# A change to a kernel

A Trainium2 kernel in raw Bass for eight cores. Each change is traced through the code before it is run; then its result is given, and at the end why.

## The inputs

From the reference program:

~~~python
kernel_name = 'mk_sandwich_d1_jaxref_2048_9138f5'
~~~

The reference program's inputs, by name, type and shape, before any split over the cores:

~~~text
L0_attn_hidden_states: float32 [4, 2048, 2048]
L0_attn_wq_a: float32 [2048, 64]
L0_attn_q_a_norm_w: float32 [64]
L0_attn_wq_b: float32 [64, 2048]
L0_attn_wkv_a: float32 [2048, 128]
L0_attn_kv_a_norm_w: float32 [64]
L0_attn_wkv_b: float32 [64, 2048]
L0_attn_wo: float32 [1024, 2048]
L0_ffn_W: float32 [2048, 2048]
L0_ffn_b: float32 [2048]
L0_ffn_lora_A: float32 [8, 16, 2048]
L0_ffn_lora_B: float32 [8, 2048, 16]
L0_ffn_gate_w: float32 [8, 2048]
L0_ffn_gate_b: float32 [8]
~~~

## The kernel

This version passes the check below. Parts that the changes do not touch are left out, as marked.

~~~python
import contextlib
import math
import numpy as np
import concourse.bass as bass
import concourse.mybir as mybir
from concourse.bass_utils import run_bass_kernel_spmd
F32 = mybir.dt.float32
BF16 = mybir.dt.bfloat16
AF = mybir.ActivationFunctionType
ALU = mybir.AluOpType
AX = mybir.AxisListType
D = 2048
SEQ = 2048
NB = 4
NH = 16
RT_F = 16
RT_O = 8
NQ = 1024
NE = 6
LAG = 3
NX = 5
SCALE = 128.0 ** -0.5
EPS_LN = 1e-5
EPS_RMS = 1e-6
GR = 4
NXT = 6
X_USES = []
for _rt in range(RT_F):
    if _rt >= GR and _rt % GR == 2:
        X_USES.append(("R", _rt // GR - 1))
    if _rt >= GR and _rt % GR == 3:
        X_USES += [("V", GR * (_rt // GR - 1) + i, half) for i in (0, 1) for half in (0, 1)]
    if _rt >= 2 * GR and _rt % GR == 0:
        X_USES += [("V", GR * (_rt // GR - 2) + i, half) for i in (2, 3) for half in (0, 1)]
X_USES += [("V", RT_F - 2 * GR + i, half) for i in (2, 3) for half in (0, 1)]
X_USES.append(("R", RT_F // GR - 1))
N_XA = len(X_USES)
X_USES += [("V", RT_F - GR + i, half) for i in range(GR) for half in (0, 1)]
X_AT = {use: k for k, use in enumerate(X_USES)}
def _yarn_cos_sin(seq_len=SEQ, dim=64):
    ROPE_BASE, FACTOR = 10000.0, 40.0
    BETA_FAST, BETA_SLOW = 32.0, 1.0
    ORIG_MAX, MSCALE = 4096, 0.707
    def mscale(scale, m=1.0):
        if scale <= 1:
            return 1.0
        return 0.1 * m * math.log(scale) + 1.0
    exponents = np.arange(0, dim, 2, dtype=np.float64) / dim
    freq_extra = 1.0 / ROPE_BASE ** exponents
    freq_inter = 1.0 / (FACTOR * ROPE_BASE ** exponents)
    def corr_dim(num_rot):
        return dim * math.log(ORIG_MAX / (num_rot * 2 * math.pi)) / (2 * math.log(ROPE_BASE))
# ... lines 53 to 67 left out
_PERM = np.arange(64).reshape(32, 2).T.reshape(64).copy()
_PERM_ROT = _PERM[(np.arange(64) + 32) % 64].copy()
class Ev:
    def __init__(self, st, nc, name):
        self.sem = st.enter_context(nc.semaphore(name))
        self.n = 0
    def after(self, inst):
        inst.then_inc(self.sem, 1)
        self.n += 1
        return self.n
class Stretch:
    def __init__(self, nc, at, end):
        self.nc, self.at, self.end = nc, at, end
    def take(self, name, shape, dt=BF16):
        size = int(np.prod(shape[1:])) * (4 if dt == F32 else 2)
        t = self.nc.alloc_sbuf_tensor_at(name, shape, dt, offset=self.at)
        self.at += -(-size // 32) * 32
        assert self.at <= self.end, (name, self.at, self.end)
        return t
SB_LO, SB_HI = 16512, 229344
def build_full():
    nc = bass.Bass("TRN2", target_bir_lowering=False)
    def din(name, shape):
        return nc.dram_tensor(name, shape, F32, kind="ExternalInput").ap()
# ... lines 92 to 108 left out
    out_d = nc.dram_tensor("out", [NQ, D], F32, kind="ExternalOutput").ap()
    with contextlib.ExitStack() as ST:
        E = ST.enter_context
        def sem(name):
            return E(nc.semaphore(name))
        always = Stretch(nc, SB_LO, SB_HI)
        ident_b = always.take("ident_b", [128, 128])
        ones_b = always.take("ones_b", [128, 128])
        ones_f = always.take("ones_f", [128, 1])
# ... lines 118 to 134 left out
        QX = [amem.take(f"QX{i}", [128, NQ]) for i in range(2)]
# ... lines 136 to 139 left out
        u_s = amem.take("u_s", [64, 512], F32)
        t_s = amem.take("t_s", [64, 512], F32)
        wmem = Stretch(nc, amem.at, SB_HI)
        d0 = wmem.at
        woL = [wmem.take(f"woL{p}", [128, NQ]) for p in range(8)]
        wo_b = wmem.take("wo_b", [128, 8 * D])
        Wt_sb = [wmem.take(f"Wt{t}", [128, D]) for t in range(RT_F)]
        agw_b = wmem.take("agw_b", [128, RT_F * 136])
        bcat_b = wmem.take("bcat_b", [128, D])
        one = Stretch(nc, d0, SB_HI)
        wkvbv_b = one.take("wkvbv_b", [64, NH * 64])
        sq = one.take("sq", [128, 512], F32)
        rs = one.take("rs", [128, 512], F32)
        blk_f = one.take("blk_f", [128, 128], F32)
        wqnt_b = one.take("wqnt_b", [64, NH * 64])
        wknt_b = one.take("wknt_b", [64, NH * 64])
        wqkva_b = one.take("wqkva_b", [128, RT_F * 256])
        st6 = [one.take(f"st6{i}", [128, 24], F32) for i in range(2)]
        mv = [one.take(f"mv{i}", [128, 2], F32) for i in range(2)]
        rstd = [one.take(f"rstd{i}", [128, 1], F32) for i in range(2)]
        xtmp = [one.take(f"xtmp{i}", [128, D], F32) for i in range(NXT)]
        lnb = [one.take(f"lnb{i}", [128, D]) for i in range(3)]
        slab = [one.take(f"slab{i}", [128, RT_F * 512]) for i in range(2)]
        two = Stretch(nc, a0, b0)
        xr = [two.take(f"xr{i}", [128, D], F32) for i in range(2)]
        three = Stretch(nc, b0, d0)
        xr += [three.take(f"xr{i}", [128, D], F32) for i in range(2, NX)]
        ln2b = [three.take(f"ln2b{i}", [128, D]) for i in range(2)]
        lnT2 = [three.take(f"lnT2_{i}", [128, D]) for i in range(2)]
        st6b = [three.take(f"st6b{i}", [128, 24], F32) for i in range(2)]
        st6c = [three.take(f"st6c{i}", [128, 24], F32) for i in range(2)]
        st6f = [three.take(f"st6f{i}", [128, 24], F32) for i in range(2)]
        mvb = [three.take(f"mvb{i}", [128, 2], F32) for i in range(2)]
        mvc = [three.take(f"mvc{i}", [128, 2], F32) for i in range(2)]
        mvf = [three.take(f"mvf{i}", [128, 2], F32) for i in range(2)]
        rstdb = [three.take(f"rstdb{i}", [128, 1], F32) for i in range(2)]
        rstdc = [three.take(f"rstdc{i}", [128, 1], F32) for i in range(2)]
        rstdf = [three.take(f"rstdf{i}", [128, 1], F32) for i in range(2)]
        nbw = three.take("nbw", [128, RT_O], F32)
        nbf = [three.take(f"nbf{i}", [128, 1], F32) for i in range(2)]
        nbo = [three.take(f"nbo{i}", [128, 1], F32) for i in range(2)]
# ... lines 181 to 192 left out
        psP = [PS1.enter_context(nc.psum_tensor(f"psP{i}", [128, 1024], F32)) for i in range(2)]
        psA = PS1.enter_context(nc.psum_tensor("psA", [128, 512], F32))
        psB = PS1.enter_context(nc.psum_tensor("psB", [128, 512], F32))
        psX = [PS1.enter_context(nc.psum_tensor(f"psX{i}", [128, 512], F32)) for i in range(2)]
        PS1.close()
        PS2 = contextlib.ExitStack()
        psS = [PS2.enter_context(nc.psum_tensor(f"psS{i}", [128, 1024], F32)) for i in range(2)]
        psO = [PS2.enter_context(nc.psum_tensor(f"psO{i}", [128, 512], F32)) for i in range(3)]
        psPr = PS2.enter_context(nc.psum_tensor("psPr", [128, 512], F32))
        PS2.close()
        psW = E(nc.psum_tensor("psW", [128, 2048], F32))
        psF = E(nc.psum_tensor("psF", [128, 2048], F32))
        d_small, d_rope, d_wq = sem("d_small"), sem("d_rope"), sem("d_wq")
        d_wqk, d_wkvbv, d_ident = sem("d_wqk"), sem("d_wkvbv"), sem("d_ident")
        d_rows, d_wqkva = sem("d_rows"), sem("d_wqkva")
        d_x = [sem(f"d_x{i}") for i in range(NXT)]
        d_wo, d_agw, d_bcat = sem("d_wo"), sem("d_agw"), sem("d_bcat")
        d_wt = [sem(f"d_wt{t}") for t in range(RT_F)]
        d_xr = [sem(f"d_xr{i}") for i in range(NX)]
        d_out = [sem(f"d_out{i}") for i in range(NX)]
        d_last = sem("d_last")
        p_eps, p_V1, p_blk = sem("p_eps"), sem("p_V1"), sem("p_blk")
        v_wq, v_stat, x_ln = sem("v_wq"), sem("v_stat"), sem("x_ln")
        a_lnrs, a_rstd, a_sq, a_lns, a_rs = sem("a_lnrs"), sem("a_rstd"), sem("a_sq"), sem("a_lns"), sem("a_rs")
        t_T, a_slab = sem("t_T"), sem("a_slab")
        t_PA, t_PB, t_X, x_X = sem("t_PA"), sem("t_PB"), sem("t_X"), sem("x_X")
        v_kp, v_ct, v_VL = sem("v_kp"), sem("v_ct"), sem("v_VL")
        p_row = sem("p_row")
        t_wqk, v_wqk, p_one, v_den = sem("t_wqk"), sem("v_wqk"), sem("p_one"), sem("v_den")
        v_den0 = sem("v_den0")
        t_S, t_O, t_Qa, t_Qb = sem("t_S"), sem("t_O"), sem("t_Qa"), sem("t_Qb")
        t_den, t_BC, a_exp = sem("t_den"), sem("t_BC"), sem("a_exp")
        v_qa, v_qx, v_oev, v_rec, v_wol = sem("v_qa"), sem("v_qx"), sem("v_oev"), sem("v_rec"), sem("v_wol")
        t_W, v_mvb, a_rb, v_x1 = sem("t_W"), sem("v_mvb"), sem("a_rb"), sem("v_x1")
        v_mvc, a_rc, v_ln2 = sem("v_mvc"), sem("a_rc"), sem("v_ln2")
        t_T2, a_T2, t_A, a_A = sem("t_T2"), sem("a_T2"), sem("t_A"), sem("a_A")
        v_e2, a_e2, v_xaw, t_XT, a_xaT = sem("v_e2"), sem("a_e2"), sem("v_xaw"), sem("t_XT"), sem("a_xaT")
        t_F, v_mvf, a_rf, v_nbo, v_y, a_out = sem("t_F"), sem("v_mvf"), sem("a_rf"), sem("v_nbo"), sem("v_y"), sem("a_out")
        vs = Ev(ST, nc, "v_self")
        as_ = Ev(ST, nc, "a_self")
        blk = E(nc.Block())
        @blk.sync
        def _sync(sp):
            for dst, src in ((qnw_b, qnw_d), (kvnw_b, kvnw_d), (gateb_b, gateb_d)):
                sp.dma_start(out=dst[:, :], in_=src[:, :]).then_inc(d_small, 16)
            for rt in range(RT_F):
                if rt >= NXT:
                    sp.wait_ge(x_ln, rt - NXT + 1)
                sp.dma_start(out=xtmp[rt % NXT][:, :],
                             in_=x_full[rt * 128:(rt + 1) * 128, :]).then_inc(d_x[rt % NXT], 16)
            sp.wait_ge(v_qx, 2 * NH)
            for q in range(NX):
                if q == 2:
                    sp.wait_ge(t_S, NH * RT_F)
                    sp.wait_ge(t_O, 2 * NH)
                sp.dma_start(out=xr[q][:, :],
                             in_=x_full[q * 128:(q + 1) * 128, :]).then_inc(d_xr[q], 16)
            for q in range(RT_O - 1):
                sp.wait_ge(a_out, q + 1)
                sp.dma_start(out=out_d[q * 128:(q + 1) * 128, :],
                             in_=xr[q % NX][:, :]).then_inc(d_out[q % NX], 16)
                if q + NX < RT_O:
                    sp.wait_ge(d_out[q % NX], 16 * (q // NX + 1))
                    sp.dma_start(out=xr[q % NX][:, :],
                                 in_=x_full[(q + NX) * 128:(q + NX + 1) * 128, :]).then_inc(d_xr[q % NX], 16)
            for c in range(4):
                sp.wait_ge(a_out, RT_O + c)
                sp.dma_start(out=out_d[(RT_O - 1) * 128:RT_O * 128, c * 512:(c + 1) * 512],
                             in_=xr[(RT_O - 1) % NX][:, c * 512:(c + 1) * 512]).then_inc(d_last, 16)
            for i in range(NX):
                sp.wait_ge(d_out[i], 16 * len(range(i, RT_O - 1, NX)))
            sp.wait_ge(d_last, 64)
        @blk.gpsimd
        def _pool(pl):
            pl.dma_start(out=ident_b[:, :], in_=ident_d[:, :]).then_inc(d_ident, 16)
            pl.dma_start(out=wqkva_b[:, :].rearrange("p (t c) -> p t c", c=256),
                         in_=wqkva_d.rearrange("(t p) c -> p t c", p=128)).then_inc(d_wqkva, 16)
# ... lines 270 to 290 left out
            pl.memset(wqbaug_b[0:64, NH * 192:], 0.0).then_inc(p_one, 1)
            pl.wait_ge(p_one, 4)
            for rt in range(RT_F):
                pl.memset(Vsb[rt][:, :].rearrange("p (h c) -> p h c", c=65)[:, :, 64:65],
                          1.0).then_inc(p_V1, 1)
            pl.memset(ones_b[:, :], 1.0).then_inc(p_row, 1)
            pl.memset(brow_b[:, :], 0.0).then_inc(p_row, 1)
            pl.wait_ge(p_row, 2)
            pl.dma_start(out=brow_b[0:1, :], in_=brow_d[:, :]).then_inc(d_rows, 16)
            pl.wait_ge(t_PB, RT_F // GR)
            pl.dma_start(out=wo_b[:, :].rearrange("p (t c) -> p t c", c=D),
                         in_=wo_d.rearrange("(t p) c -> p t c", p=128)).then_inc(d_wo, 16)
            for t in range(RT_F):
                pl.dma_start(out=Wt_sb[t][:, :],
                             in_=wt_d[t * 128:(t + 1) * 128, :]).then_inc(d_wt[t], 16)
            pl.dma_start(out=agw_b[:, :].rearrange("p (t c) -> p t c", c=136),
                         in_=agw_d.rearrange("(t p) c -> p t c", p=128)).then_inc(d_agw, 16)
            pl.dma_start(out=bcat_b[:, :], in_=bcat_d[:, :]).then_inc(d_bcat, 16)
        @blk.tensor
        def _tensor(te):
            def transposes(rt):
                te.wait_ge(x_ln, rt + 1)
                for half in range(2):
                    if rt >= 1:
                        te.wait_ge(a_slab, 2 * (rt - 1) + half + 1)
                    for t in range(8):
                        tt = half * 8 + t
                        mm = te.matmul(psP[half][:, t * 128:(t + 1) * 128],
                                       lnb[rt % 3][:, tt * 128:(tt + 1) * 128], ident_b[:, :],
                                       start=True, stop=True)
                    mm.then_inc(t_T, 1)
            def project(g):
                if g == 0:
                    te.wait_ge(d_wqkva, 16)
                te.wait_ge(a_slab, 2 * GR * (g + 1))
                if g >= 1:
                    te.wait_ge(a_sq, g)
                    te.wait_ge(v_ct, g)
                for ps, c, done in ((psA, 0, t_PA), (psB, 128, t_PB)):
                    for t in range(RT_F):
                        mm = te.matmul(ps[:, :], wqkva_b[:, t * 256 + c:t * 256 + c + 128],
                                       slab[g % 2][:, t * 512:(t + 1) * 512], start=(t == 0),
                                       stop=(t == RT_F - 1), skip_group_check=True)
                    mm.then_inc(done, 1)
            def wait_x(k):
                if 2 <= k < N_XA + 2:
                    te.wait_ge(x_X, k - 1)
                elif k >= N_XA + 2:
                    te.wait_ge(v_VL, k - 1 - N_XA)
            def squares(g):
                k = X_AT["R", g]
                if g == 0:
                    te.wait_ge(p_blk, 3)
                te.wait_ge(a_sq, g + 1)
                wait_x(k)
                te.matmul(psX[k % 2][:, :], blk_f[:, :], sq[:, :], start=True,
                          stop=True).then_inc(t_X, 1)
            def values(rt):
                if rt == 0:
                    te.wait_ge(d_wkvbv, 16)
                te.wait_ge(v_ct, rt // GR + 1)
                for half in range(2):
                    k = X_AT["V", rt, half]
                    wait_x(k)
                    te.matmul(psX[k % 2][:, :], cT[0:64, rt * 128:(rt + 1) * 128],
                              wkvbv_b[:, half * 512:(half + 1) * 512], start=True,
                              stop=True).then_inc(t_X, 1)
            def merge_qk():
                te.wait_ge(d_wqk, 32)
                for h in range(NH):
                    mm = te.matmul(psP[0][0:64, h * 64:(h + 1) * 64], wqnt_b[:, h * 64:(h + 1) * 64],
                                   wknt_b[:, h * 64:(h + 1) * 64], start=True, stop=True)
                mm.then_inc(t_wqk, 1)
            te.wait_ge(d_ident, 16)
            for rt in range(RT_F):
                transposes(rt)
                if rt >= 2 * GR and rt % GR == 0:
                    values(rt - 2 * GR + 2)
                    values(rt - 2 * GR + 3)
                if rt >= GR and rt % GR == 0:
                    project(rt // GR - 1)
                if rt >= GR and rt % GR == 2:
                    squares(rt // GR - 1)
                if rt >= GR and rt % GR == 3:
                    values(rt // GR * GR - GR)
                    values(rt // GR * GR - GR + 1)
            values(RT_F - GR - 2)
            values(RT_F - GR - 1)
            te.wait_ge(a_slab, 2 * RT_F)
            merge_qk()
            te.wait_ge(v_wq, 1)
            te.wait_ge(v_wqk, 1)
            te.wait_ge(p_one, 4)
            te.wait_ge(v_ct, RT_O // GR)
            for c in range(2):
                te.matmul(psP[c][:, 0:512], wqbaug_b[:, 0:128], rqT[:, c * 512:(c + 1) * 512],
                          start=True, stop=True).then_inc(t_Qa, 1)
                te.matmul(psP[c][:, 512:1024], wqbaug_b[:, 128:256], rqT[:, c * 512:(c + 1) * 512],
                          start=True, stop=True).then_inc(t_Qb, 1)
            project(RT_F // GR - 1)
            squares(RT_F // GR - 1)
            def query_a(h, c):
                mm = te.matmul(psPr[:, :], wqbaug_b[:, h * 192:h * 192 + 128],
                               rqT[:, c * 512:(c + 1) * 512], start=True, stop=True)
                if c == 1:
                    mm._wait_ge(v_qx, 2 * h + 1)
                elif h == 1:
                    mm._wait_ge(v_VL, 2 * GR)
                elif h >= 3:
                    mm._wait_ge(v_wol, 2 * (h - 2))
                elif h == 2:
                    mm._wait_ge(v_qx, 4)
                mm.then_inc(t_Qa, 1)
            def query_b(h, c):
                te.matmul(psPr[:, :], wqbaug_b[:, h * 192 + 128:h * 192 + 256],
                          rqT[:, c * 512:(c + 1) * 512], start=True,
                          stop=True).then_inc(t_Qb, 1)._wait_ge(v_qa, 2 * h + c + 1)
            def den_flip(h):
                te.wait_ge(v_den, 2 * h + 2)
                if h + 2 < NH:
                    te.wait_ge(v_qx, 2 * (h + 2) + 2)
                else:
                    te.wait_ge(v_wol, 2 * h)
                for c in range(8):
                    mm = te.matmul(psPr[:, c:c + 1], den_b[:, c * 128:(c + 1) * 128],
                                   ones_f[:, 0:1], start=True, stop=True)
                mm.then_inc(t_den, 1)
            def rec_spread(h, half):
                if half == 0:
                    te.wait_ge(v_rec, h + 1)
                else:
                    te.wait_ge(v_wol, 2 * h + 1)
                for c in range(4):
                    mm = te.matmul(psPr[:, c * 128:(c + 1) * 128],
                                   bass.AP(recT_b, 4 * half + c, [[8, 128], [0, 128]]),
                                   ident_b[:, :], start=True, stop=True)
                mm.then_inc(t_BC, 1)
            def scores(g):
                h, kt = divmod(g, RT_F)
                if kt == 0:
                    te.wait_ge(v_qx, 2 * h + 2)
                for c in range(2):
                    mm = te.matmul(psS[g % 2][:, c * 512:(c + 1) * 512],
                                   cT[:, kt * 128:(kt + 1) * 128],
                                   QX[h % 2][:, c * 512:(c + 1) * 512], start=True, stop=True)
                    if c == 0 and g >= 2:
                        mm._wait_ge(a_exp, g - 1)
                mm.then_inc(t_S, 1)
            def attend(g):
                h, kt = divmod(g, RT_F)
                for c in range(2):
                    i = 2 * h + c
                    mm = te.matmul(psO[i % 3][0:65, :], Vsb[kt][:, h * 65:(h + 1) * 65],
                                   eS[g % NE][:, c * 512:(c + 1) * 512], start=(kt == 0),
                                   stop=(kt == RT_F - 1), skip_group_check=True)
                    if kt == 0 and i >= 3:
                        mm._wait_ge(v_oev, i - 2)
                    if kt == RT_F - 1:
                        mm.then_inc(t_O, 1)
# ... lines 450 to 454 left out
            for g in range(NH * RT_F):
                h, kt = divmod(g, RT_F)
                scores(g)
                if g >= LAG:
                    attend(g - LAG)
                if h == 0 and kt in (0, 2, 3, 5):
                    values(RT_F - GR + (0, 2, 3, 5).index(kt))
                if h == 0 and kt == 11:
                    te.wait_ge(v_VL, 2 * GR)
                if h + 1 < NH:
# ... lines 465 to 482 left out
            def project_part(q, ps, c, pairs):
                for p in pairs:
                    mm = te.matmul(ps[:, c * 512:(c + 1) * 512], woL[p][:, q * 128:(q + 1) * 128],
                                   wo_b[:, p * D + c * 512:p * D + (c + 1) * 512],
                                   start=(p == 0), stop=(p == 7), skip_group_check=True)
                return mm
            def project_out(q, ps):
                for c in range(4):
                    project_part(q, ps, c, range(8)).then_inc(t_W, 1)
            def flip2(q):
                te.wait_ge(v_ln2, q + 1)
                te.wait_ge(v_x1, q + 1)
                for bi in range(4):
                    for t in range(4):
                        tt = bi * 4 + t
                        mm = te.matmul(psW[:, tt * 128:(tt + 1) * 128],
                                       ln2b[q % 2][:, tt * 128:(tt + 1) * 128], ident_b[:, :],
                                       start=True, stop=True)
                    mm.then_inc(t_T2, 1)
            def gate(q):
                for t in range(RT_F):
                    if t % 4 == 0:
                        te.wait_ge(a_T2, 4 * q + t // 4 + 1)
                    mm = te.matmul(psW[:, 0:136], lnT2[q % 2][:, t * 128:(t + 1) * 128],
                                   agw_b[:, t * 136:(t + 1) * 136], start=(t == 0),
                                   stop=(t == RT_F - 1), skip_group_check=True)
                mm.then_inc(t_A, 1)
            def feed(q, c):
                for t in range(RT_F):
                    if q == 0 and c == 0:
                        te.wait_ge(d_wt[t], 16)
                    te.matmul(psF[:, c * 512:(c + 1) * 512], lnT2[q % 2][:, t * 128:(t + 1) * 128],
                              Wt_sb[t][:, c * 512:(c + 1) * 512], start=(t == 0), stop=False,
                              skip_group_check=True)
            def flip_xa(q):
                te.wait_ge(v_xaw, q + 1)
                te.matmul(psF[:, 1536:1664], xaw[q % 2][:, :], ident_b[:, :], start=True,
                          stop=True).then_inc(t_XT, 1)
            def feed_end(q, c):
                te.matmul(psF[:, c * 512:(c + 1) * 512], xaT[q % 2][:, :],
                          bcat_b[:, c * 512:(c + 1) * 512], start=False, stop=False,
                          skip_group_check=True)
                te.matmul(psF[:, c * 512:(c + 1) * 512], ones_b[:, :],
                          brow_b[:, c * 512:(c + 1) * 512], start=False, stop=True,
                          skip_group_check=True).then_inc(t_F, 1)
            te.wait_ge(d_wo, 16)
            te.wait_ge(v_wol, 2 * (NH - 2))
# ... lines 530 to 559 left out
                    flip2(q + 1)
                feed(q, 3)
                feed_end(q, 3)
                if q + 1 < RT_O:
                    gate(q + 1)
                if q + 2 < RT_O:
                    te.wait_ge(a_A, q + 2)
                    project_out(q + 2, psW)
        @blk.scalar
        def _scalar(ac):
            def inv_std(rt):
                i2 = rt % 2
                ac.wait_ge(v_stat, rt + 1)
                if rt >= 2:
                    ac.wait_ge(x_ln, rt - 1)
                ac.activation(rstd[i2][:, :], mv[i2][:, 1:2], AF.Ln,
                              bias=eps_b[:, 0:1]).then_inc(a_lnrs, 1)
                ac.wait_ge(a_lnrs, rt + 1)
                ac.activation(rstd[i2][:, :], rstd[i2][:, :], AF.Exp,
                              scale=-0.5).then_inc(a_rstd, 1)
            def slab_out(rt):
                for half in range(2):
                    ac.wait_ge(t_T, 2 * rt + half + 1)
                    if rt >= 2 * GR and half == 0:
                        ac.wait_ge(t_PB, rt // GR - 1)
                    ac.activation(
                        slab[rt // GR % 2][:, :].rearrange("p (t r) -> p t r", r=512)[
                            :, half * 8:(half + 1) * 8, rt % GR * 128:(rt % GR + 1) * 128],
                        psP[half][:, :].rearrange("p (t r) -> p t r", r=128),
                        AF.Identity).then_inc(a_slab, 1)
            def square(g):
                own = g < RT_O // GR
                ac.wait_ge(t_PA, g + 1)
                if g >= 1:
                    ac.wait_ge(t_X, X_AT["R", g - 1] + 1)
                mm = ac.activation(sq[0:64, :], psA[0:64, :], AF.Square)
                if own:
                    ac.wait_ge(t_PB, g + 1)
                    mm = ac.activation(sq[64:128, :], psB[0:64, :], AF.Square)
                mm.then_inc(a_sq, 1)
            def inv_rms(g):
                k = X_AT["R", g]
                n = 128 if g < RT_O // GR else 64
                ac.wait_ge(t_X, k + 1)
                if g >= 1:
                    ac.wait_ge(v_ct, g)
                ac.activation(rs[0:n, :], psX[k % 2][0:n, :], AF.Ln, scale=1.0 / 64.0,
                              bias=eps_r[0:n, 0:1]).then_inc(x_X, 1)
                ac.wait_ge(x_X, k + 1)
                ac.activation(rs[0:n, :], rs[0:n, :], AF.Exp, scale=-0.5).then_inc(a_rs, 1)
            def values_out(rt):
                for half in range(2):
                    k = X_AT["V", rt, half]
                    ac.wait_ge(t_X, k + 1)
                    ac.activation(
                        Vsb[rt][:, half * 520:(half + 1) * 520].rearrange("p (h c) -> p h c", c=65)[:, :, 0:64],
                        psX[k % 2][:, :].rearrange("p (h c) -> p h c", c=64),
                        AF.Identity).then_inc(x_X, 1)
            ac.wait_ge(p_eps, 2)
            inv_std(0)
            for rt in range(RT_F):
                if rt + 1 < RT_F:
                    inv_std(rt + 1)
                if rt >= GR and rt % GR == 1:
                    square(rt // GR - 1)
                slab_out(rt)
                if rt >= 2 * GR and rt % GR == 0:
                    values_out(rt - 2 * GR + 2)
                    values_out(rt - 2 * GR + 3)
                if rt >= GR and rt % GR == 2:
                    inv_rms(rt // GR - 1)
                if rt >= GR and rt % GR == 3:
                    values_out(rt // GR * GR - GR)
                    values_out(rt // GR * GR - GR + 1)
            values_out(RT_F - GR - 2)
            values_out(RT_F - GR - 1)
            square(RT_F // GR - 1)
            inv_rms(RT_F // GR - 1)
            for g in range(NH * RT_F):
                ac.activation(eS[g % NE][:, :], psS[g % 2][:, :], AF.Exp,
                              scale=SCALE).then_inc(a_exp, 1)._wait_ge(t_S, g + 1)
            def rsd(dst, mvt):
                n = as_.after(ac.activation(dst[:, :], mvt[:, 1:2], AF.Ln, bias=eps_b[:, 0:1]))
                ac.wait_ge(as_.sem, n)
                return ac.activation(dst[:, :], dst[:, :], AF.Exp, scale=-0.5)
            def rs_wo(q):
                ac.wait_ge(v_mvb, q + 1)
                rsd(rstdb[q % 2], mvb[q % 2]).then_inc(a_rb, 1)
            def rs_ln2(q):
                ac.wait_ge(v_mvc, q + 1)
                rsd(rstdc[q % 2], mvc[q % 2]).then_inc(a_rc, 1)
            def rs_ff(q):
                ac.wait_ge(v_mvf, q + 1)
                rsd(rstdf[q % 2], mvf[q % 2]).then_inc(a_rf, 1)
            def flip2_out(q):
                if q >= 2:
                    ac.wait_ge(t_F, 4 * (q - 1))
                for bi in range(4):
                    ac.wait_ge(t_T2, 4 * q + bi + 1)
                    ac.activation(lnT2[q % 2][:, bi * 512:(bi + 1) * 512],
                                  psW[:, bi * 512:(bi + 1) * 512], AF.Identity).then_inc(a_T2, 1)
            def gate_out(q):
                ac.wait_ge(t_A, q + 1)
                if q >= 2:
                    ac.wait_ge(v_xaw, q - 1)
                ac.activation(a_sb[q % 2][:, :], psW[:, 0:136], AF.Identity).then_inc(a_A, 1)
            def gate_exp(q):
                ac.wait_ge(v_e2, q + 1)
                ac.activation(e2s[:, :], e2s[:, :], AF.Exp).then_inc(a_e2, 1)
            def xa_out(q):
                ac.wait_ge(t_XT, q + 1)
                if q >= 2:
                    ac.wait_ge(t_F, 4 * (q - 1))
                ac.activation(xaT[q % 2][:, :], psF[:, 1536:1664], AF.Identity).then_inc(a_xaT, 1)
            def shift_out(q):
                ac.wait_ge(v_nbo, q + 1)
                for c in range(4 if q == RT_O - 1 else 1):
                    cols = slice(c * 512, (c + 1) * 512) if q == RT_O - 1 else slice(0, D)
                    ac.wait_ge(v_y, q + 1 + c)
                    ac.activation(xr[q % NX][:, cols], xr[q % NX][:, cols], AF.Identity,
                                  bias=nbo[q % 2][:, 0:1]).then_inc(a_out, 1)
            rs_wo(0)
            rs_ln2(0)
# ... lines 683 to 696 left out
                    rs_wo(q + 2)
                if q + 1 < RT_O:
                    xa_out(q + 1)
                if q + 2 < RT_O:
                    rs_ln2(q + 2)
                    flip2_out(q + 2)
                    gate_out(q + 2)
        @blk.vector
        def _vector(ve):
            def ln_stats(rt):
                i2 = rt % 2
                ve.wait_ge(d_x[rt % NXT], 16 * (rt // NXT + 1))
                for i in range(4):
                    n = vs.after(ve.bn_stats(st6[i2][:, i * 6:(i + 1) * 6],
                                             xtmp[rt % NXT][:, i * 512:(i + 1) * 512]))
                ve.wait_ge(vs.sem, n)
                if rt >= 2:
                    ve.wait_ge(a_lnrs, rt - 1)
                    ve.wait_ge(x_ln, rt - 1)
                ve.bn_aggr(mv[i2][:, :], st6[i2][:, :]).then_inc(v_stat, 1)
            def norm(rt):
                i2 = rt % 2
                ve.wait_ge(a_rstd, rt + 1)
                if rt >= 3:
                    ve.wait_ge(t_T, 2 * (rt - 2))
                ve.tensor_scalar(lnb[rt % 3][:, :], xtmp[rt % NXT][:, :], mv[i2][:, 0:1],
                                 rstd[i2][:, 0:1], ALU.subtract, op1=ALU.mult).then_inc(x_ln, 1)
            def rope_keys(g):
                cols = slice(g * 512, (g + 1) * 512)
                if g == 0:
                    ve.wait_ge(d_rope, 32)
                ve.wait_ge(t_PB, g + 1)
                if g >= 1:
                    ve.wait_ge(v_kp, g)
                ve.tensor_tensor(u_s[:, :], psA[64:128, :], cosk_b[:, cols], ALU.mult)
                n = vs.after(ve.tensor_tensor(t_s[:, :], psB[64:128, :], sink_b[:, cols], ALU.mult))
                ve.wait_ge(vs.sem, n)
                ve.tensor_tensor(cT[64:128, cols], u_s[:, :], t_s[:, :], ALU.add).then_inc(v_kp, 1)
            def latents(g):
                cols = slice(g * 512, (g + 1) * 512)
                if g == 0:
                    ve.wait_ge(d_small, 48)
                ve.wait_ge(a_rs, g + 1)
                if g < RT_O // GR:
                    ve.tensor_tensor(rqT[0:64, cols], psB[0:64, :], rs[64:128, :], ALU.mult)
                ve.scalar_tensor_tensor(cT[0:64, cols], psA[0:64, :], kvnw_b[:, 0:1], rs[0:64, :],
                                        ALU.mult, ALU.mult).then_inc(v_ct, 1)
            wq3 = wqbaug_b[0:64, 0:NH * 192].rearrange("p (h c) -> p h c", c=192)
            ln_stats(0)
            for rt in range(RT_F):
                if rt + 1 < RT_F:
                    ln_stats(rt + 1)
                if rt >= GR and rt % GR == 3:
                    latents(rt // GR - 1)
                norm(rt)
                if rt >= GR and rt % GR == 1:
                    rope_keys(rt // GR - 1)
                if rt == GR:
                    ve.wait_ge(d_wq, 16)
                    ve.wait_ge(d_small, 48)
                    ve.tensor_scalar(wq3[:, :, 64:192], wq3[:, :, 64:192], qnw_b[:, 0:1], None,
                                     ALU.mult).then_inc(v_wq, 1)
            ve.memset(den_b[:, :], 0.0).then_inc(v_den0, 1)
            ve.wait_ge(t_wqk, 1)
            ve.tensor_scalar(wq3[:, :, 0:64], psP[0][0:64, :].rearrange("p (h c) -> p h c", c=64),
                             qnw_b[:, 0:1], None, ALU.mult).then_inc(v_wqk, 1)
            def query_a(h, c):
                cols = slice(c * 512, (c + 1) * 512)
                ve.wait_ge(t_Qa, 2 * h + c + 1)
                if h >= 2 and c == 0:
                    ve.wait_ge(t_S, (h - 1) * RT_F)
                ve.tensor_copy(QX[h % 2][0:64, cols], psPr[0:64, :])
                ve.tensor_tensor(u_s[:, :], psPr[64:128, :], cosk_b[:, cols],
                                 ALU.mult).then_inc(v_qa, 1)
            def query_b(h, c):
                cols = slice(c * 512, (c + 1) * 512)
                ve.wait_ge(t_Qb, 2 * h + c + 1)
                n = vs.after(ve.tensor_tensor(t_s[:, :], psPr[0:64, :], sink_b[:, cols], ALU.mult))
                ve.wait_ge(vs.sem, n)
                ve.tensor_tensor(QX[h % 2][64:128, cols], u_s[:, :], t_s[:, :],
                                 ALU.add).then_inc(v_qx, 1)
            def heads_evict(h, c):
                i = 2 * h + c
                ve.wait_ge(t_O, i + 1)
                if h >= 1:
                    ve.wait_ge(v_wol, 2 * (h - 1) + c + 1)
                ve.tensor_copy(O_s[:, c * 512:(c + 1) * 512],
                               psO[i % 3][0:65, :]).then_inc(v_oev, 1)
            def den_split(h, c):
                cols = slice(c * 512, (c + 1) * 512)
                ve.wait_ge(v_oev, 2 * h + c + 1)
                if h >= 1:
                    ve.wait_ge(t_den, h)
                n = vs.after(ve.tensor_copy(den_b[0:1, cols], O_s[64:65, cols]))
                ve.wait_ge(vs.sem, n)
                ve.tensor_tensor(den_b[32:33, cols], O_s[64:65, cols], den_b[0:1, cols],
                                 ALU.subtract).then_inc(v_den, 1)
            def inverse(h):
                ve.wait_ge(t_den, h + 1)
                with nc.allow_low_precision(reason="1/denom stored bf16 for the broadcast matmul"):
                    ve.reciprocal(recT_b[:, :], psPr[:, 0:8]).then_inc(v_rec, 1)
            def heads_out(h, c):
                p, ph = h // 2, h % 2
                cols = slice(c * 512, (c + 1) * 512)
                ve.wait_ge(v_oev, 2 * h + 2)
                ve.wait_ge(t_BC, 2 * h + c + 1)
                ve.tensor_tensor(woL[p][ph * 64:(ph + 1) * 64, cols], O_s[0:64, cols],
                                 psPr[0:64, :], ALU.mult).then_inc(v_wol, 1)
            ve.wait_ge(v_kp, RT_F // GR - 1)
            for c in range(2):
                cols = slice(c * 512, (c + 1) * 512)
                ve.wait_ge(t_Qb, c + 1)
                ve.tensor_copy(QX[0][0:64, cols], psP[c][0:64, 0:512])
                ve.tensor_tensor(u_s[:, :], psP[c][64:128, 0:512], cosk_b[:, cols],
                                 ALU.mult).then_inc(v_qa, 1)
                n = vs.after(ve.tensor_tensor(t_s[:, :], psP[c][0:64, 512:1024], sink_b[:, cols],
                                              ALU.mult))
                ve.wait_ge(vs.sem, n)
                ve.tensor_tensor(QX[0][64:128, cols], u_s[:, :], t_s[:, :],
# ... lines 816 to 820 left out
            for rt in range(RT_F - GR, RT_F):
                for half in range(2):
                    k = X_AT["V", rt, half]
                    ve.wait_ge(t_X, k + 1)
                    ve.tensor_copy(
                        Vsb[rt][:, half * 520:(half + 1) * 520].rearrange("p (h c) -> p h c", c=65)[:, :, 0:64],
                        psX[k % 2][:, :].rearrange("p (h c) -> p h c", c=64)).then_inc(v_VL, 1)
            ve.wait_ge(v_den0, 1)
# ... lines 829 to 851 left out
            def wo_stats(q, ps, c):
                ve.wait_ge(t_W, 4 * q + c + 1)
                return vs.after(ve.bn_stats(st6b[q % 2][:, c * 6:(c + 1) * 6],
                                            ps[:, c * 512:(c + 1) * 512]))
            def wo_mean(q, n):
                ve.wait_ge(vs.sem, n)
                ve.bn_aggr(mvb[q % 2][:, :], st6b[q % 2][:, :]).then_inc(v_mvb, 1)
            def wo_add(q, ps):
# ... lines 860 to 862 left out
                ve.scalar_tensor_tensor(xq[:, :], ps[:, :], rstdb[q % 2][:, 0:1], xq[:, :],
                                        ALU.mult, ALU.add).then_inc(v_x1, 1)
                ve.wait_ge(v_x1, q + 1)
                for c in range(4):
# ... lines 867 to 870 left out
                ve.scalar_tensor_tensor(nbw[:, q:q + 1], mvb[q % 2][:, 0:1], -1.0,
                                        rstdb[q % 2][:, :], ALU.mult, ALU.mult)
            def ln2(q):
                ve.wait_ge(a_rc, q + 1)
                if q >= 2:
                    ve.wait_ge(t_T2, 4 * (q - 1))
                ve.tensor_scalar(ln2b[q % 2][:, :], xr[q % NX][:, :], mvc[q % 2][:, 0:1],
                                 rstdc[q % 2][:, 0:1], ALU.subtract, op1=ALU.mult).then_inc(v_ln2, 1)
            def gate_a(q):
                ve.wait_ge(a_A, q + 1)
                n = vs.after(ve.tensor_tensor(lg[:, :], a_sb[q % 2][:, 128:136], gateb_b[:, :],
                                              ALU.add))
                ve.wait_ge(vs.sem, n)
                n = vs.after(ve.max(m8[:, :], lg[:, :]))
                ve.wait_ge(vs.sem, n)
                ve.tensor_tensor(e2s[:, :], m8[:, 1:2], m8[:, 0:1], ALU.subtract).then_inc(v_e2, 1)
            def gate_b(q):
                ve.wait_ge(a_e2, q + 1)
# ... lines 889 to 891 left out
                ve.wait_ge(vs.sem, n)
                n = vs.after(ve.tensor_tensor(g2[:, :], e2s[:, :], g1[:, :], ALU.mult))
                ve.wait_ge(vs.sem, n)
                n = vs.after(ve.tensor_tensor(gd[:, :], g1[:, :], g2[:, :], ALU.subtract))
                ve.wait_ge(vs.sem, n)
                ve.tensor_scalar(w8a[:, :], lg[:, :], m8[:, 0:1], gd[:, 0:1], ALU.is_ge, op1=ALU.mult)
                n = vs.after(ve.tensor_scalar(w8[:, :], lg[:, :], m8[:, 1:2], g2[:, 0:1], ALU.is_ge,
                                              op1=ALU.mult))
                ve.wait_ge(vs.sem, n)
                n = vs.after(ve.tensor_tensor(w8[:, :], w8[:, :], w8a[:, :], ALU.add))
# ... lines 902 to 904 left out
                ve.tensor_tensor(xaw[q % 2][:, :].rearrange("p (a b) -> p a b", a=8),
                                 a_sb[q % 2][:, 0:128].rearrange("p (a b) -> p a b", a=8),
                                 bass.AP(w8, 0, [[8, 128], [1, 8], [0, 16]]),
                                 ALU.mult).then_inc(v_xaw, 1)
            def ff_stats(q, c):
                ve.wait_ge(t_F, 4 * q + c + 1)
                return vs.after(ve.bn_stats(st6f[q % 2][:, c * 6:(c + 1) * 6],
                                            psF[:, c * 512:(c + 1) * 512]))
            def ff_mean(q, n):
                ve.wait_ge(vs.sem, n)
                ve.bn_aggr(mvf[q % 2][:, :], st6f[q % 2][:, :]).then_inc(v_mvf, 1)
            def ff_add(q):
# ... lines 917 to 920 left out
                n = vs.after(ve.scalar_tensor_tensor(nbf[q % 2][:, :], mvf[q % 2][:, 0:1], -1.0,
                                                     rstdf[q % 2][:, :], ALU.mult, ALU.mult))
                for c in range(4 if q == RT_O - 1 else 1):
                    cols = slice(c * 512, (c + 1) * 512) if q == RT_O - 1 else slice(0, D)
                    ve.scalar_tensor_tensor(xq[:, cols], psF[:, cols], rstdf[q % 2][:, 0:1],
                                            xq[:, cols], ALU.mult, ALU.add).then_inc(v_y, 1)
                    if c == 0:
                        ve.wait_ge(vs.sem, n)
# ... lines 929 to 960 left out
def make_in_maps(ins):
# ... lines 962 to 969 left out
    W = np.asarray(ins["L0_ffn_W"], dtype=np.float32)
# ... lines 971 to 1003 left out
    for c in range(8):
        b, half = c // 2, c % 2
        order = np.arange(SEQ) if half == 0 else np.r_[NQ:SEQ, 0:NQ]
        m = dict(shared)
        m["x_full"] = np.ascontiguousarray(hs[b][order])
# ... lines 1009 to 1012 left out
def kernel(**ins):
    in_maps = make_in_maps(ins)
    nc = build_full()
    res = run_bass_kernel_spmd(nc, in_maps, core_ids=list(range(8)))
    out = np.empty((NB, SEQ, D), np.float32)
    for c in range(8):
        b, half = c // 2, c % 2
        out[b, half * NQ:(half + 1) * NQ, :] = np.asarray(res.results[c]["out"])
    return out
~~~

## The check

Each version is built for the chip and then run in the instruction-level simulator with its race detector on. The run must end, and the outputs must be finite and agree with the reference within bounds. A version can fail by a data race, a semaphore race, a deadlock, NaN or inf, wrong values, a read of memory that it has not written, or a refusal by the build. The simulator fills memory that was never written with NaN and refuses most reads of bytes that still belong to an earlier tile.

## Change 1, to the kernel above

~~~diff
--- before.py
+++ after.py
@@ -157,6 +157,7 @@
         st6 = [one.take(f"st6{i}", [128, 24], F32) for i in range(2)]
         mv = [one.take(f"mv{i}", [128, 2], F32) for i in range(2)]
         rstd = [one.take(f"rstd{i}", [128, 1], F32) for i in range(2)]
+        nbias = [one.take(f"nbias{i}", [128, 1], F32) for i in range(2)]
         xtmp = [one.take(f"xtmp{i}", [128, D], F32) for i in range(NXT)]
         lnb = [one.take(f"lnb{i}", [128, D]) for i in range(3)]
         slab = [one.take(f"slab{i}", [128, RT_F * 512]) for i in range(2)]
@@ -214,7 +215,8 @@
         p_eps, p_V1, p_blk = sem("p_eps"), sem("p_V1"), sem("p_blk")
         v_wq, v_stat, x_ln = sem("v_wq"), sem("v_stat"), sem("x_ln")
         a_lnrs, a_rstd, a_sq, a_lns, a_rs = sem("a_lnrs"), sem("a_rstd"), sem("a_sq"), sem("a_lns"), sem("a_rs")
-        t_T, a_slab = sem("t_T"), sem("a_slab")
+        d_T = [sem(f"d_T{i}") for i in range(3)]
+        v_nb = sem("v_nb")
         t_PA, t_PB, t_X, x_X = sem("t_PA"), sem("t_PB"), sem("t_X"), sem("x_X")
         v_kp, v_ct, v_VL = sem("v_kp"), sem("v_ct"), sem("v_VL")
         p_row = sem("p_row")
@@ -235,11 +237,21 @@
         def _sync(sp):
             for dst, src in ((qnw_b, qnw_d), (kvnw_b, kvnw_d), (gateb_b, gateb_d)):
                 sp.dma_start(out=dst[:, :], in_=src[:, :]).then_inc(d_small, 16)
-            for rt in range(RT_F):
-                if rt >= NXT:
-                    sp.wait_ge(x_ln, rt - NXT + 1)
+            def load(rt):
                 sp.dma_start(out=xtmp[rt % NXT][:, :],
                              in_=x_full[rt * 128:(rt + 1) * 128, :]).then_inc(d_x[rt % NXT], 16)
+            for rt in range(NXT):
+                load(rt)
+            for rt in range(RT_F):
+                sp.wait_ge(x_ln, rt + 1)
+                if rt >= 2 * GR:
+                    sp.wait_ge(t_PB, rt // GR - 1)
+                sp.dma_start_transpose(
+                    out=slab[rt // GR % 2][:, :].rearrange("p (t r) -> p t r", r=512)[
+                        :, :, rt % GR * 128:(rt % GR + 1) * 128],
+                    in_=lnb[rt % 3][:, :]).then_inc(d_T[rt % 3], 16)
+                if rt + NXT < RT_F:
+                    load(rt + NXT)
             sp.wait_ge(v_qx, 2 * NH)
             for q in range(NX):
                 if q == 2:
@@ -308,21 +320,11 @@
             pl.dma_start(out=bcat_b[:, :], in_=bcat_d[:, :]).then_inc(d_bcat, 16)
         @blk.tensor
         def _tensor(te):
-            def transposes(rt):
-                te.wait_ge(x_ln, rt + 1)
-                for half in range(2):
-                    if rt >= 1:
-                        te.wait_ge(a_slab, 2 * (rt - 1) + half + 1)
-                    for t in range(8):
-                        tt = half * 8 + t
-                        mm = te.matmul(psP[half][:, t * 128:(t + 1) * 128],
-                                       lnb[rt % 3][:, tt * 128:(tt + 1) * 128], ident_b[:, :],
-                                       start=True, stop=True)
-                    mm.then_inc(t_T, 1)
             def project(g):
                 if g == 0:
                     te.wait_ge(d_wqkva, 16)
-                te.wait_ge(a_slab, 2 * GR * (g + 1))
+                for rt in range(GR * g, GR * (g + 1)):
+                    te.wait_ge(d_T[rt % 3], 16 * (rt // 3 + 1))
                 if g >= 1:
                     te.wait_ge(a_sq, g)
                     te.wait_ge(v_ct, g)
@@ -363,7 +365,6 @@
                 mm.then_inc(t_wqk, 1)
             te.wait_ge(d_ident, 16)
             for rt in range(RT_F):
-                transposes(rt)
                 if rt >= 2 * GR and rt % GR == 0:
                     values(rt - 2 * GR + 2)
                     values(rt - 2 * GR + 3)
@@ -376,7 +377,6 @@
                     values(rt // GR * GR - GR + 1)
             values(RT_F - GR - 2)
             values(RT_F - GR - 1)
-            te.wait_ge(a_slab, 2 * RT_F)
             merge_qk()
             te.wait_ge(v_wq, 1)
             te.wait_ge(v_wqk, 1)
@@ -577,16 +577,13 @@
                 ac.wait_ge(a_lnrs, rt + 1)
                 ac.activation(rstd[i2][:, :], rstd[i2][:, :], AF.Exp,
                               scale=-0.5).then_inc(a_rstd, 1)
-            def slab_out(rt):
-                for half in range(2):
-                    ac.wait_ge(t_T, 2 * rt + half + 1)
-                    if rt >= 2 * GR and half == 0:
-                        ac.wait_ge(t_PB, rt // GR - 1)
-                    ac.activation(
-                        slab[rt // GR % 2][:, :].rearrange("p (t r) -> p t r", r=512)[
-                            :, half * 8:(half + 1) * 8, rt % GR * 128:(rt % GR + 1) * 128],
-                        psP[half][:, :].rearrange("p (t r) -> p t r", r=128),
-                        AF.Identity).then_inc(a_slab, 1)
+            def norm(rt):
+                i2 = rt % 2
+                ac.wait_ge(v_nb, rt + 1)
+                if rt >= 3:
+                    ac.wait_ge(d_T[rt % 3], 16 * (rt // 3))
+                ac.activation(lnb[rt % 3][:, :], xtmp[rt % NXT][:, :], AF.Identity,
+                              bias=nbias[i2][:, 0:1], scale=rstd[i2][:, 0:1]).then_inc(x_ln, 1)
             def square(g):
                 own = g < RT_O // GR
                 ac.wait_ge(t_PA, g + 1)
@@ -617,12 +614,13 @@
                         AF.Identity).then_inc(x_X, 1)
             ac.wait_ge(p_eps, 2)
             inv_std(0)
+            norm(0)
             for rt in range(RT_F):
                 if rt + 1 < RT_F:
                     inv_std(rt + 1)
+                    norm(rt + 1)
                 if rt >= GR and rt % GR == 1:
                     square(rt // GR - 1)
-                slab_out(rt)
                 if rt >= 2 * GR and rt % GR == 0:
                     values_out(rt - 2 * GR + 2)
                     values_out(rt - 2 * GR + 3)
@@ -714,13 +712,13 @@
                     ve.wait_ge(a_lnrs, rt - 1)
                     ve.wait_ge(x_ln, rt - 1)
                 ve.bn_aggr(mv[i2][:, :], st6[i2][:, :]).then_inc(v_stat, 1)
-            def norm(rt):
+            def norm_bias(rt):
                 i2 = rt % 2
                 ve.wait_ge(a_rstd, rt + 1)
-                if rt >= 3:
-                    ve.wait_ge(t_T, 2 * (rt - 2))
-                ve.tensor_scalar(lnb[rt % 3][:, :], xtmp[rt % NXT][:, :], mv[i2][:, 0:1],
-                                 rstd[i2][:, 0:1], ALU.subtract, op1=ALU.mult).then_inc(x_ln, 1)
+                if rt >= 2:
+                    ve.wait_ge(x_ln, rt - 1)
+                ve.scalar_tensor_tensor(nbias[i2][:, :], mv[i2][:, 0:1], -1.0, rstd[i2][:, :],
+                                        ALU.mult, ALU.mult).then_inc(v_nb, 1)
             def rope_keys(g):
                 cols = slice(g * 512, (g + 1) * 512)
                 if g == 0:
@@ -748,7 +746,7 @@
                     ln_stats(rt + 1)
                 if rt >= GR and rt % GR == 3:
                     latents(rt // GR - 1)
-                norm(rt)
+                norm_bias(rt)
                 if rt >= GR and rt % GR == 1:
                     rope_keys(rt // GR - 1)
                 if rt == GR:
~~~

### Trace

1. Hunks in order.
- Hunk 1 adds `nbias` (2 tiles of [128,1] F32) to the `one` stretch, ahead of `xtmp`, `lnb` and `slab`.
- Hunk 2 drops semaphores `t_T` and `a_slab`, and adds `d_T[0..2]` and `v_nb`.
- Hunk 3 changes SP: six loads up front, then per `rt` a wait on `x_ln`, a DMA transpose `lnb[rt % 3]` -> `slab`, and the load of `rt + NXT`.
- Hunks 4 to 6 change PE: `transposes` goes, `project` waits on `d_T`, and the `a_slab` wait before `merge_qk` goes.
- Hunk 7 changes ACT: `slab_out` goes and `norm` arrives, writing `lnb` and incrementing `x_ln`.
- Hunk 8 calls `norm(0)` before the ACT loop and `norm(rt + 1)` after `inv_std(rt + 1)`.
- Hunks 9 and 10 change DVE: `norm` becomes `norm_bias`, which writes `nbias` and increments `v_nb`; its place in the loop is kept.

2. Space. The `one` stretch sums to 10240 (wkvbv, sq, rs, wqnt, wknt) + 512 + 8192 + 192 + 64 + 64 + 64 (new) + 49152 + 12288 + 32768 = 113536 bytes. `wmem` starts at the same `d0` and takes 16384 + 32768 + 65536 + 4352 + 4096 = 123136 bytes under the same limit. The addition fits.

3. Is the transpose legal? It is issued from SP, moves bf16, reads 128 partitions and writes SBUF. The Trainium skill's DMA page asks for HWDGE, a 2-byte dtype, a partition dimension that is a multiple of 16 and 32-byte alignment. Every `take` rounds to 32 bytes from 16512 (516 x 32), and the inner offset `rt % GR * 128` is 256 bytes times a small integer. All transposes come from one stream, SP, so the two-stream corruption warning does not apply. The destination view is [128, 16, 128], matching 2048 columns cut into 16 blocks. The builder's exact shape check is not printed and is not used for the verdict.

4. Reuse of `lnb`. ACT `norm(3)` waits `d_T[0]` >= 16, the full count of transpose 0. `norm(15)` waits `d_T[0]` >= 80, after transposes 0, 3, 6, 9 and 12. Transpose 3 is issued only after `x_ln` >= 4, which follows that wait, so two DMAs never fill one `d_T` semaphore together. `project(0)` waits `d_T[0]` >= 16, `d_T[1]` >= 16, `d_T[2]` >= 16, then `d_T[0]` >= 32: rows 0 to 3, complete.

5. Reuse of `slab`. At `rt = 8` SP waits `t_PB` >= 1, so `project(0)` has read `slab[0]`; at `rt = 12` it waits 2. The half-buffer order is closed by `sp.wait_ge(t_PB, rt // GR - 1)`.

6. Reuse of `xtmp`, `rstd`, `mv` and `nbias`. `load(6)` follows `x_ln` >= 1. ACT's read is then complete, and DVE's stats read is earlier in the chain `v_stat` -> `a_rstd` -> `v_nb` -> `x_ln`. `inv_std(2)` waits `x_ln` >= 1, which covers `norm(0)`'s read of `rstd[0]` and, through `v_nb`, `norm_bias(0)`'s read. `norm_bias(2)` waits `x_ln` >= 1 before rewriting `nbias[0]`. `bn_aggr` for `rt = 2` waits `x_ln` >= 1, after `norm_bias(0)` read `mv[0]`. ACT takes scale and bias as [128,1] pointers, which the ScalarE page allows. The value is `x*rstd - mean*rstd`, the same normalisation.

7. Removed PE wait `a_slab, 2 * RT_F`: it protected `psP` against ACT's reads. Nothing now uses `psP` before `merge_qk` in the printed code. Uses of `a_slab` or `t_T` in the left-out lines cannot be seen.

8. Does the first pass run? DVE does `ln_stats(0)`, `ln_stats(1)`, then `norm_bias(0)` waiting `a_rstd` >= 1. ACT does `inv_std(0)`, then `norm(0)` waiting `v_nb` >= 1. This closes. At loop `rt`, ACT now also demands `v_nb` >= rt + 2, meaning `norm_bias(rt + 1)`, which DVE issues in its own trip `rt + 1`. ACT therefore depends on DVE one trip ahead, where formerly it needed only `ln_stats(rt + 1)` from DVE's trip `rt`.

9. Which DVE waits stand between? Middle trips:
- DVE trip 5: `norm_bias(5)`, then `rope_keys(0)` waiting `t_PB` >= 1. Of the transposes, PE's `project(0)` needs only 0 to 3, done. It passes.
- ACT trip 5: `inv_std(6)`, `norm(6)` waiting `v_nb` >= 7. DVE trip 6 gives `ln_stats(7)`, `norm_bias(6)`. ACT passes, then `square(0)` runs with `t_PA` and `t_PB` met, giving `a_sq` = 1.
- PE trip 6: `squares(0)` waits `a_sq` >= 1 and `p_blk`, then raises `t_X`.

10. ACT trip 6: `inv_std(7)`, which needs `v_stat` >= 8 from DVE's `ln_stats(7)` in trip 6, passes. Then `norm(7)` executes `ac.wait_ge(v_nb, rt + 1)`, which is `v_nb` >= 8. Only after that in trip 6 comes `inv_rms(0)` (`rt % GR == 2`), whose last instruction makes `a_rs` = 1.

11. DVE trip 7: `ln_stats(8)` (needs `d_x[2]` >= 32, `a_lnrs` >= 7, `x_ln` >= 7; all met). Then `latents(0)`, because `rt % GR == 3`, executes `ve.wait_ge(a_rs, g + 1)`, which is `a_rs` >= 1. Only after it comes `norm_bias(7)`, the eighth increment of `v_nb`.

12. Can another instruction supply either count? `v_nb` is incremented only in `norm_bias`, once per call, so calls 0 to 6 give 7. `a_rs` is incremented only in `inv_rms`, whose first call is the one behind `norm(7)`. Both queues are in order, so ACT waits for `v_nb` = 8 behind DVE, and DVE waits for `a_rs` = 1 behind ACT. The cycle is closed on every schedule.

13. Was this cycle present before? ACT trip 6 formerly did `inv_std(7)` and `slab_out(6)`, which needed DVE's `norm(6)` from trip 6 only. `inv_rms(0)` could therefore run before DVE's `latents(0)`. Moving `norm` to ACT one trip ahead created the dependency.

14. Ranking: the ACT/DVE cycle at `norm(7)` and `latents(0)` is certain and comes before any output. No race or unwritten read was found earlier. A builder refusal of the transpose view is the only fault that could precede it, and nothing printed supports one. The forecast is that SP, PE and the rest stall behind this pair and the run does not end.

Verdict before the run: it deadlocks (chance of passing: 3 in 100).

### Result

The version deadlocked.

~~~text
DeadlockException: Deadlock detected!
simulate(): machine quiescent with 5 timeline(s) still parked — deadlock:
  Core 0: ACT waits for DVE, DVE waits for ACT.
  Core 0: ACT is stuck at I-3312 (EventSemaphore, just before kernel.py:585): v_nb (Sem158) is 7 and must be >= 8. DVE I-4082 (TensorScalarPtr, kernel.py:720) would add 1, but comes 5 instructions after I-4077, where DVE is stuck; 8 more instructions would add to it.
  Core 0: DVE is stuck at I-4077 (EventSemaphore, just before kernel.py:739): a_rs (Sem154) is 0 and must be >= 1. ACT I-3318 (Activation, kernel.py:606) would add 1, but comes 6 instructions after I-3312, where ACT is stuck; 3 more instructions would add to it.
  Core 0: SP is stuck at I-218 (EventSemaphore, just before kernel.py:249): x_ln (Sem149) is 7 and must be >= 8. ACT I-3314 (Activation, kernel.py:585) would add 1, but comes 2 instructions after I-3312, where ACT is stuck; 8 more instructions would add to it.
  Core 0: PL is stuck at I-335 (EventSemaphore, just before kernel.py:313): t_PB (Sem160) is 1 and must be >= 4. PE I-455 (Matmult, kernel.py:333) would add 1, but comes 56 instructions after I-399, where PE is stuck; 2 more instructions would add to it.
  Core 0: PE is stuck at I-399 (EventSemaphore, just before kernel.py:357): v_ct (Sem164) is 0 and must be >= 1. DVE I-4079 (TensorScalarPtr, kernel.py:740) would add 1, but comes 2 instructions after I-4077, where DVE is stuck; 3 more instructions would add to it.
~~~

## Trying a fix

Steps 10 to 12 found this: ACT holds `v_nb` at 7 of 8 before `norm(7)`, DVE holds `a_rs` at 0 of 1 in `latents(0)`. The repair must issue `norm_bias(rt)` before `latents`, which also mends trips 11 and 15.

~~~diff
--- before.py
+++ after.py
@@ -745,7 +745,7 @@
                 if rt + 1 < RT_F:
                     ln_stats(rt + 1)
+                norm_bias(rt)
                 if rt >= GR and rt % GR == 3:
                     latents(rt // GR - 1)
-                norm_bias(rt)
                 if rt >= GR and rt % GR == 1:
                     rope_keys(rt // GR - 1)
~~~

`norm_bias(7)` needs only `a_rstd` >= 8 and `x_ln` >= 6, both supplied before ACT parks, so `norm(7)` and `inv_rms(0)` follow and `latents(0)` is released. Trips 11 and 15 close likewise; `rope_keys` already follows `norm_bias`. No count or space changes. The remaining risk is the first full use of the transposed layout, whose values the deadlock hid, and the left-out lines. Chance of passing: 84 in 100.

The patched version passed the check.

The patched version passed, so the printed order now ends and the values under the DMA transposes agree with the reference, which the deadlock had hidden. It was not run on a chip. The patch cures the fault and keeps `norm(rt + 1)` one trip ahead on ACT. It gives up issuing `latents` ahead of `norm_bias` in trips 7, 11 and 15. Calling `norm(rt)` in ACT's trip `rt` would be another place to mend, untested here, so the "must" in the try's first paragraph is too strict.

## Why change 1 failed

The deciding rule is in the code: neither in-order queue can pass its own wait, and each of the two awaited increments has one source, behind the other engine's wait. The Trainium skill's PSUM page calls the ScalarE and VectorE queues strict FIFO. Before the change, ACT's trip `rt` needed nothing from DVE beyond `norm(rt)`, so `inv_rms` never stood behind a later `latents`. A chip would hang too.

The trace in hindsight. Steps 10 to 12 decided it and hold. Step 8 is false in one word: formerly ACT needed not "only" `ln_stats(rt + 1)` from DVE's trip `rt` but also `norm(rt)`, because the old `slab_out(rt)` waited on `t_T`. Both lie in trip `rt`, so its conclusion stands, and step 13 placed the new dependence correctly against the old `slab_out(6)`. The totals of step 2 recount to 113536 and 123136 bytes. The acceptance of the transpose view, left open in steps 3 and 14, is settled for the build and the simulator: the patched version keeps that transpose and passed. Step 7 left open unseen uses of `a_slab` and `t_T`; the program was built without those names.

To carry over. When work moves to another in-order engine or to another trip, list in each engine's program order, across trips, what it waits for and what it signals later. Check that no wait stands ahead of an increment on which the awaited increment itself depends, directly or through other engines. Here the two ends lie in different trips: ACT's trip 6 and DVE's trip 7.
